# A change to a kernel

A Trainium2 kernel in raw Bass. Each change is traced through the code before it is run; then its result is given, and at the end why.

## The inputs

The reference program's inputs, by name, type and shape:

~~~text
L0_attn_hidden_states: float32 [2, 512, 256]
L0_attn_in_proj_w: float32 [1024, 256]
L0_attn_conv_w: float32 [512, 4]
L0_attn_conv_b: float32 [512]
L0_attn_x_proj_w: float32 [160, 512]
L0_attn_dt_proj_w: float32 [512, 128]
L0_attn_dt_proj_b: float32 [512]
L0_attn_A_log: float32 [512, 16]
L0_attn_D: float32 [512]
L0_attn_out_proj_w: float32 [256, 512]
L0_ffn_gate_w: float32 [64, 256]
L0_ffn_w13: float32 [64, 256, 256]
L0_ffn_w2: float32 [64, 256, 128]
~~~

## The kernel

This version passes the check below. Parts that the changes do not touch are left out, as marked.

~~~python
from contextlib import ExitStack
import concourse.bass as bass
from concourse import mybir
F32 = mybir.dt.float32
BF16 = mybir.dt.bfloat16
I32 = mybir.dt.int32
U32 = mybir.dt.uint32
ALU = mybir.AluOpType
ACT = mybir.ActivationFunctionType
AX = mybir.AxisListType
P = 128
B, L, DM = 2, 512, 256
DI, NS, DC, R = 512, 16, 4, 128
E, K, INTER = 64, 8, 128
T = B * L
NT = T // P
KD = DM // P
DT = DI // P
G = B * DT
UNITS = G * NS
TILES = T * K // P + E
WGU = KD * 2 * INTER
LAG = 3
EPS = 1e-5
C = 2
CW, CB, DTB, DSKIP, ALOG, NPAR = 0, DC, DC + 1, DC + 2, DC + 3, DC + 3 + NS
assert UNITS == P and TILES == 128 and NT == G and L == 512 and DM == 2 * P and 2 * INTER == DM
def program(nc, x, w_in, par, w_x, w_dt, w_out, w_gate, w_moe, out, bc_dram, slot_x, slot_y):
    with ExitStack() as ctx:
        def sb(name, shape, dt=F32):
            return ctx.enter_context(nc.sbuf_tensor(name, shape, dt))
        def sem(name):
            return ctx.enter_context(nc.semaphore(name))
        x_sb = sb("x_sb", [P, NT, DM])
        xT = sb("xT", [P, KD, T])
        win = sb("win", [P, KD, 2 * DI])
        xpad = sb("xpad", [P, B, DT, L + DC - 1])
        u = sb("u", [P, B, DT, L])
        dt_sb = sb("dt_sb", [P, G, L])
        dtu = sb("dtu", [P, G, L])
        bc = sb("bc", [P, NS, 2, L])
        wring = sb("wring", [P, 4, WGU])
        vring = sb("vring", [P, 4, DM])
        prob = sb("prob", [P, NT, E])
        mask = sb("mask", [P, NT, E])
        key = sb("key", [P, NT, E])
        dA = sb("dA", [P, 2, L])
        dbu = sb("dbu", [P, 2, L])
        hc = sb("hc", [P, 2, L])
        wx = sb("wx", [P, DT, R + 3 * 2 * NS])
        parts = sb("parts", [3 * 2 * NS, L], BF16)
        pick = sb("pick", [3 * 2 * NS, 2 * NS], BF16)
        wdt = sb("wdt", [P, DI])
        wout = sb("wout", [P, DT, DM])
        wgate = sb("wgate", [P, KD, E])
        ident = sb("ident", [P, P])
        ones = sb("ones", [P, P])
        tri = sb("tri", [E, E])
        thr = sb("thr", [E, 8])
        tau = sb("tau", [E, TILES])
        pars = sb("pars", [P, DT, NPAR])
        a_neg = sb("a_neg", [P, G, NS])
        a_pos = sb("a_pos", [P, DT, NS])
        d_col = sb("d_col", [P, G, 1])
        dtb2 = sb("dtb2", [P, DT, 1])
        stats = sb("stats", [P, NT, 6])
        mv = sb("mv", [P, NT, 2])
        ve = sb("ve", [P, NT])
        sd = sb("sd", [P, NT])
        rstd = sb("rstd", [P, NT])
        mx = sb("mx", [P, NT])
# ... lines 72 to 81 left out
        upto = sb("upto", [E, 1])
        tile_e = sb("tile_e", [1, TILES], I32)
        xg = sb("xg", [P, 2, 2, DM])
        th = sb("th", [P, 2, INTER])
        gt = sb("gt", [P, INTER])
        hp = sb("hp", [P, L])
        PS = [ctx.enter_context(nc.psum_tensor(f"bank{i}", [P, 512], F32)) for i in range(8)]
        zeros = bc[:, 0:2].rearrange("p a b l -> p (a b l)")
        wflat = wring[0:E].rearrange("p a b -> p (a b)")
        cum, cmp = wflat[:, 0:T], wflat[:, T:T + TILES]
        bcs = dbu
        dtr = hc
# ... lines 94 to 97 left out
        sp_d = dA
        hh = wdt[:].rearrange("p (a i) -> p a i", a=4)
        c8_junk = mask
        rest = hp
        xTs = x_sb[:, 0:2]
        ysb = x_sb[:, 2:6].rearrange("p (a b) d -> p a b d", a=2)
        diag = wring[:].rearrange("p a b -> p (a b)")[:, 0:K * P].rearrange("p (k q) -> p k q", k=K)
        u_g = u[:].rearrange("p b d l -> p (b d) l")
        rows = [xT[:].rearrange("p k t -> p (k t)").rearrange("p (k d) -> p k d", k=K),
                win[:].rearrange("p k e -> p (k e)").rearrange("p (k d) -> p k d", k=K),
                dt_sb[:, 0:DT].rearrange("p g l -> p (g l)").rearrange("p (k d) -> p k d", k=K),
                dtu[:, 0:DT].rearrange("p g l -> p (g l)").rearrange("p (k d) -> p k d", k=K)]
        Y_ACC, ROW, H, XT, GU, YT = PS[0], [PS[1], PS[2]], PS[3], PS[4], [PS[5], PS[6]], PS[7]
        COMB = [PS[4], PS[5]]
        OUT = [PS[6], PS[7], PS[1], PS[2], PS[6], PS[7]]
        ld_x, ld_x1, ld_gate, ld_in, ld_par, ld_wx, ld_wdt, ld_wout = map(
            sem, "ld_x ld_x1 ld_gate ld_in ld_par ld_wx ld_wdt ld_wout".split())
        consts, zset = sem("consts"), sem("zset")
        zeroed = sem("zeroed")
        ln, sd_ready = sem("ln"), sem("sd_ready")
        xt_ps, xt_ready = sem("xt_ps"), sem("xt_ready")
        pe_r, rt, ac_r = sem("pe_r"), sem("rt"), sem("ac_r")
        in_ps, in_ready, in_tap = sem("in_ps"), sem("in_ready"), sem("in_tap")
        conv = [sem(f"conv{d}") for d in range(DT)]
        u_ready = sem("u_ready")
        bc_ps, bc_row, bc_st = map(sem, "bc_ps bc_row bc_st".split())
        bc_ld = [sem(f"bc_ld{q}") for q in range(NS // 4)]
        split, picked = sem("split"), sem("picked")
        row_ps = [sem("row_ps0"), sem("row_ps1")]
        row_ok = [sem("row_ok0"), sem("row_ok1")]
        dr_ps, dr_ready = sem("dr_ps"), sem("dr_ready")
        dt_ps, dt_abs, dt_max = sem("dt_ps"), sem("dt_abs"), sem("dt_max")
        sp_x, sp_ln, sp_v, a_exp, small = map(sem, "sp_x sp_ln sp_v a_exp small".split())
        scat, ld_res = sem("scat"), sem("ld_res")
        dA_ok, dbu_ok, dbv_ok, scan_ok, hc_ok, hp_ok, acc_ok, y_out, yz_ok = map(
            sem, "dA_ok dbu_ok dbv_ok scan_ok hc_ok hp_ok acc_ok y_out yz_ok".split())
        xg_ld = [sem("xg_ld0"), sem("xg_ld1")]
        w_ld, v_ld = [[sem(f"{a}_ld{i}") for i in range(4)] for a in "wv"]
        y_st = [sem("y_st0"), sem("y_st1")]
        t_ok, xc_ok, gu_ok, th_ok, gt_ok, hh_ok, ye_ok, yc_ok = map(
            sem, "t_ok xc_ok gu_ok th_ok gt_ok hh_ok ye_ok yc_ok".split())
        tick = sem("tick")
        g_ld = [sem(f"g_ld{i}") for i in range(4)]
        z_ps, z_ok, c8_ok = map(sem, "z_ps z_ok c8_ok".split())
        dg_ok, cb_ok, cb_out, o_ps, fin, o_st = map(sem, "dg_ok cb_ok cb_out o_ps fin o_st".split())
        x_t = x.rearrange("(t p) d -> p t d", p=P)
        out_t = out.rearrange("(t p) d -> p t d", p=P)
        slot_x_t = slot_x.rearrange("(i j p) d -> i p j d", j=2, p=P)
        slot_y_t = slot_y.rearrange("(i j p) d -> i p j d", j=2, p=P)
        bc_v = bc_dram.rearrange("(c n) l -> c n l", c=2)
        CONSTS = 8
        RT_SUB, RT_PROB, RT_MAX, RT_REP, RT_MASK = 2, 5, 5 + NT, 5 + 2 * NT, 6 + 2 * NT
        RT_CUM0, RT_CUM, RT_NT, RT_BASE, RT_UPTO, RT_POS, RT_CMP, RT_KEY = range(RT_MASK + 1, RT_MASK + 9)
        RT_K8 = RT_KEY + NT
        RT_SLOT, RT_SLOT1, RT_TILE = RT_K8 + 1, RT_K8 + 2, RT_K8 + 3
        SP_STEPS = 5
        G1, GH, G2, G3 = 1, DT - 1, G - 2, G - 1
        QG = NS // 2
        LIGHT = 3 * QG
        V_HEAVY, V_LAST = (GH - G1) * LIGHT, (GH - G1) * LIGHT + 4 * QG
        assert V_LAST + (G2 - GH - 1) * LIGHT == TILES
        ZERO_DMAS = 16
        PARTS = [(0, 2), (2, 4), (4, 5), (5, 6), (6, 7), (7, 8)]
        block = ctx.enter_context(nc.Block())
        def at(t, i):
            return t[:, bass.ds(i, 1)].rearrange("p a l -> p (a l)")
        @block.sync
        def _(sp):
            sp.dma_start(x_sb[:, 0:NT // 2], x_t[:, 0:NT // 2]).then_inc(ld_x, 16)
            sp.dma_start(x_sb[:, NT // 2:NT], x_t[:, NT // 2:NT]).then_inc(ld_x1, 16)
            sp.dma_start(wgate[:], w_gate.rearrange("(k p) e -> p k e", p=P)).then_inc(ld_gate, 16)
            sp.dma_start(win[:], w_in.rearrange("(k p) e -> p k e", p=P)).then_inc(ld_in, 16)
            sp.dma_start(pars[:], par.rearrange("(t p) n -> p t n", p=P)).then_inc(ld_par, 16)
            sp.wait_ge(zset, 1)
            n = TILES * P // ZERO_DMAS
            for i in range(ZERO_DMAS):
                sp.dma_start(slot_x[i * n:(i + 1) * n].rearrange("(p r) d -> p (r d)", p=P), zeros).then_inc(zeroed, 16)
                if i == 0:
                    sp.dma_start(wx[:], w_x.rearrange("(t p) n -> p t n", p=P)).then_inc(ld_wx, 16)
                    sp.dma_start(wdt[:], w_dt).then_inc(ld_wdt, 16)
                    sp.dma_start(wout[:], w_out.rearrange("(t p) n -> p t n", p=P)).then_inc(ld_wout, 16)
            sp.wait_ge(bc_row, 1)
            sp.dma_start(bc_dram, bcs[0:2 * NS, 0]).then_inc(bc_st, 16)
            sp.wait_ge(bc_st, 16)
            sp.wait_ge(zeroed, 16 * ZERO_DMAS)
            sp.wait_ge(rt, RT_CUM)
            for q in range(NS // 4):
                for c in range(2):
                    sp.dma_start(bc[:, 4 * q:4 * q + 4, c], bc_v[c, 4 * q:4 * q + 4].partition_broadcast(P)).then_inc(bc_ld[q], 16)
            sp.wait_ge(rt, RT_TILE)
            for j in range(2):
                sp.sem_inc(y_st[j], 16)
            for s_ in [w_ld[3]] + v_ld[1:]:
                sp.sem_inc(s_, 16)
            def load_w(v, j, wait=True):
                e = sp.value_load(tile_e[0:1, bass.ds(v, 1)], min_val=0, max_val=E - 1)
                if wait:
                    sp.wait_ge(gu_ok, v - 2 + C)
                sp.dma_start(wring[:, j], w_moe[bass.ds(e, 1), :, 0:WGU].rearrange("a p n -> p (a n)")).then_inc(w_ld[j], 16)
            def load_v(v, j):
                e = sp.value_load(tile_e[0:1, bass.ds(v, 1)], min_val=0, max_val=E - 1)
                sp.wait_ge(ye_ok, v + C)
                sp.dma_start(vring[:, j], w_moe[bass.ds(e, 1), :, WGU:WGU + DM].rearrange("a p n -> p (a n)")).then_inc(v_ld[j], 16)
            def load_x(i, j):
                sp.dma_start(xg[:, j], slot_x_t[bass.ds(i, 1)].rearrange("a p j d -> p (a j) d")).then_inc(xg_ld[j], 16)
            def store_y(i, j):
                sp.dma_start(slot_y_t[bass.ds(i, 1)].rearrange("a p j d -> p (a j) d"), ysb[:, j]).then_inc(y_st[j], 16)
            load_w(0, 0, False)
            load_w(1, 1, False)
            sp.wait_ge(scat, 16 * NT * K)
            load_x(0, 0)
            load_x(1, 1)
            def quad(Q, last=False):
                for i in range(4):
                    load_v(4 * Q + i, i)
                    if not last or i < 2:
                        load_w(4 * Q + 2 + i, (2 + i) % 4)
                    if i % 2 and not last:
                        sp.wait_ge(t_ok, 4 * Q + i + 1)
                        load_x(2 * Q + 2 + i // 2, i // 2)
                    if i % 2:
                        sp.wait_ge(yc_ok, 4 * Q + i + 1 + C)
                        store_y(2 * Q + i // 2, i // 2)
            with sp.Fori(0, TILES // 4 - 1) as Q:
                quad(Q)
            quad(TILES // 4 - 1, last=True)
            sp.wait_ge(yc_ok, TILES + 2 + C)
            store_y(TILES // 2, 0)
            sp.wait_ge(gu_ok, TILES + C)
            for j in range(2):
                sp.wait_ge(y_st[j], 16 * (TILES // 4) + 16 + (16 if j == 0 else 0))
            sp.dma_start(x_sb[:], x_t).then_inc(ld_res, 16)
            for i, (t0, t1) in enumerate(PARTS):
                sp.wait_ge(fin, i + 1)
                sp.dma_start(out_t[:, t0:t1], x_sb[:, t0:t1]).then_inc(o_st, 16)
            sp.wait_ge(o_st, 16 * len(PARTS))
        @block.gpsimd
        def _(pool):
            nc.gpsimd.memset(zeros, 0.0).then_inc(zset, 1)
            nc.gpsimd.memset(ones[:], 1.0).then_inc(consts, 1)
            nc.gpsimd.memset(xpad[:, :, :, 0:DC - 1], 0.0).then_inc(consts, 1)
            nc.gpsimd.iota(thr[:], [[P, 8]], base=0, channel_multiplier=0,
                           allow_small_or_imprecise_dtypes=True).then_inc(consts, 1)
            nc.gpsimd.iota(tau[:], [[1, TILES]], base=0, channel_multiplier=0,
                           allow_small_or_imprecise_dtypes=True).then_inc(consts, 1)
            nc.gpsimd.memset(wring[:, 3], 0.0).then_inc(consts, 1)
            nc.gpsimd.memset(vring[:], 0.0).then_inc(consts, 1)
            pool.wait_ge(consts, 6)
            nc.gpsimd.affine_select(out=ident[:], in_=ones[:], compare_op=ALU.is_equal, fill=0.0, base=0,
                                    pattern=[[-1, P]], channel_multiplier=1).then_inc(consts, 1)
            nc.gpsimd.affine_select(out=tri[:], in_=ones[0:E, 0:E], compare_op=ALU.is_gt, fill=0.0, base=0,
                                    pattern=[[1, E]], channel_multiplier=-1).then_inc(consts, 1)
            pool.wait_ge(consts, CONSTS)
            pool.wait_ge(rt, RT_SLOT)
            pool.wait_ge(zeroed, 16 * ZERO_DMAS)
            for t in range(NT):
                for k in range(K):
                    pool.indirect_dma_start(
                        slot_x, bass.IndirectOffsetOnAxis(ap=slot[:, t * K + k:t * K + k + 1], axis=0),
                        x_sb[:, t, :], None).then_inc(scat, 16)
            def spread_u(g, n, j):
                pool.wait_ge(scan_ok, g * NS + n + C - 1)
                pool.sem_inc(tick, 1)
                nc.gpsimd.tensor_tensor(dbu[:, j], at(dtu, g), bc[:, bass.ds(n, 1), 0].rearrange(
                    "p a l -> p (a l)"), ALU.mult).then_inc(dbu_ok, 1)
            def add_pair(r):
                pool.wait_ge(hc_ok, G1 * NS + 2 * r + 2 + C)
                pool.wait_ge(acc_ok, G1 * NS + 2 * r + C)
                nc.gpsimd.tensor_tensor(hp[:], hc[:, 0], hc[:, 1], ALU.add).then_inc(hp_ok, 1)
            def pair(g, q):
                spread_u(g, 2 * q, 0)
                add_pair((g - G1) * QG + q - 1)
                spread_u(g, 2 * q + 1, 1)
            with pool.Fori(G1, DT) as g:
                with pool.Fori(0, QG) as q:
# ... lines 273 to 277 left out
            add_pair((G2 - G1) * QG - 1)
            pool.wait_ge(y_st[0], 16 * (TILES // 4 + 1) + 16)
            pool.wait_ge(y_st[1], 16 * (TILES // 4) + 16)
            pool.wait_ge(z_ps, G)
            pool.wait_ge(dA_ok, DT * NS)
            pool.wait_ge(dbu_ok, (DT - 1) * NS)
            pool.wait_ge(dbv_ok, NS)
            for t in range(NT):
                if t >= 4:
                    pool.wait_ge(cb_ok, K * (t - 2))
                for k in range(K):
                    pool.indirect_dma_start(
                        rows[t % 4][:, k, :], None, slot_y,
                        bass.IndirectOffsetOnAxis(ap=slot_r[:, t * K + k:t * K + k + 1], axis=0)).then_inc(g_ld[t % 4], 16)
        @block.vector
        def _(dve):
            def conv_block(d):
                dve.wait_ge(in_ready, 2 * d + 2)
                dve.wait_ge(in_tap, 2 * d + 2)
                for j in range(DC - 1):
                    if j:
                        dve.wait_ge(conv[d], j)
                    nc.vector.scalar_tensor_tensor(u[:, :, d], xpad[:, :, d, j:j + L], pars[:, d, CW + j:CW + j + 1],
                                                   u[:, :, d], ALU.mult, ALU.add).then_inc(conv[d], 1)
# ... lines 302 to 338 left out
            dve.wait_ge(ld_par, 16)
            dve.wait_ge(consts, CONSTS)
            conv_block(0)
            dve.wait_ge(pe_r, 2)
# ... lines 343 to 368 left out
            dve.wait_ge(pe_r, 5)
            nc.vector.tensor_scalar(tile_e[:], PS[4][0:1, P:P + TILES], float(E - 1), None, ALU.min).then_inc(rt, 1)
            for d in range(1, DT):
                conv_block(d)
# ... lines 373 to 389 left out
            def over_zero(g):
                dve.wait_ge(dt_abs, g + 1)
                nc.vector.tensor_scalar(dt_sb[:, g], PS[4 + g % 4][:], dtb2[:, g % DT], 0.0, ALU.add, ALU.max).then_inc(dt_max, 1)
# ... lines 393 to 410 left out
            dve.wait_ge(sp_v, SP_STEPS * G)
            for s_ in (scan_ok, hc_ok, hh_ok):
                dve.sem_inc(s_, C)
            dve.sem_inc(y_out, 1)
            def spread_u(g, n, j):
                dve.wait_ge(scan_ok, g * NS + n + C - 1)
                nc.vector.tensor_tensor(dbu[:, j], at(dtu, g), bc[:, bass.ds(n, 1), 0].rearrange("p a l -> p (a l)"),
                                        ALU.mult).then_inc(dbv_ok, 1)
            def scan(g, n, j):
                s = g * NS + n
                dve.wait_ge(dA_ok, s + 1)
                dve.wait_ge(hc_ok, s + C)
                nc.vector.tensor_tensor_scan(H[:], dA[:, j], dbu[:, j], 0.0, ALU.mult, ALU.add).then_inc(scan_ok, 1)
            def times_c(g, n, j, alone=True):
                s = g * NS + n
                if alone:
                    dve.wait_ge(acc_ok, s + C - 1)
                dve.wait_ge(scan_ok, s + C + 1)
                nc.vector.tensor_tensor(hc[:, j], H[:], bc[:, bass.ds(n, 1), 1].rearrange("p a l -> p (a l)"),
                                        ALU.mult).then_inc(hc_ok, 1)
            def finish_group(g):
                dve.wait_ge(acc_ok, (g + 1) * NS + C)
                nc.vector.scalar_tensor_tensor(at(u_g, g), at(u_g, g), at(d_col, g), Y_ACC[:], ALU.mult, ALU.add).then_inc(y_out, 1)
                dve.wait_ge(y_out, g + 2)
                nc.vector.tensor_tensor(at(u_g, g), at(u_g, g), at(z_sb, g), ALU.mult).then_inc(yz_ok, 1)
            def hidden(v, j4):
                j, w = (j4 + 1) % 2, (j4 + 3) % 4
                dve.wait_ge(th_ok, v + 1)
                dve.wait_ge(hh_ok, v + C)
                nc.vector.scalar_tensor_tensor(gt[:], th[:, j], 1.0, GU[j][:, 0:INTER], ALU.add, ALU.mult).then_inc(gt_ok, 1)
                dve.wait_ge(ye_ok, v - 1 + C)
                dve.wait_ge(gt_ok, v + 1)
                nc.vector.scalar_tensor_tensor(hh[:, w], gt[:], 0.5, GU[j][:, INTER:2 * INTER],
                                               ALU.mult, ALU.mult).then_inc(hh_ok, 1)
            def pair0(g, q, count, after=None):
                for j in range(2):
                    n = 2 * q + j
                    dve.wait_ge(dbv_ok, count + n + 1)
                    scan(g, n, j)
                    if j == 0 or after is None:
                        spread_u(g, n + 1, 1 - j)
                    elif len(after):
                        spread_u(after[0], 0, 0)
                    times_c(g, n, j)
# ... lines 455 to 462 left out
            pair0(0, QG - 1, 0, ())
            def unit(g, q, j, tiles, weights, ready=True):
                n, r = 2 * q + j, (g - G1) * QG + q
                dve.wait_ge(dbu_ok, (g - G1) * NS + n + 1)
                scan(g, n, j)
                hidden(*tiles[0])
                if j == 0:
                    dve.wait_ge(hp_ok, r + 1)
                times_c(g, n, j, False)
                if len(tiles) == 2:
                    hidden(*tiles[1])
                for i, k in enumerate(weights):
                    nc.vector.scalar_tensor_tensor(
                        c8_junk[:, 2 * j + i], at(key, q), k8[:, bass.ds(q, 1), bass.ds(k, 1)].rearrange("p a b -> p (a b)"),
                        at(prob, q), ALU.is_equal, ALU.mult,
                        accum_out=c8[:, bass.ds(q, 1), bass.ds(k, 1)].rearrange("p a b -> p (a b)")).then_inc(c8_ok, 1)
            def light(g, v, weights):
                for c in range(4):
                    unit(g, c, 0, [(v + 3 * c, 3 * c % 4), (v + 3 * c + 1, (3 * c + 1) % 4)], weights[0])
                    unit(g, c, 1, [(v + 3 * c + 2, (3 * c + 2) % 4)], weights[1])
                    if c == 0:
                        finish_group(g - 1)
                for c in range(4, QG):
                    unit(g, c, 0, [(v + 3 * c, 3 * c % 4), (v + 3 * c + 1, (3 * c + 1) % 4)], weights[0])
                    unit(g, c, 1, [(v + 3 * c + 2, (3 * c + 2) % 4)], weights[1])
            def row_c(m):
                dve.wait_ge(row_ps[1], m + 1)
                dve.wait_ge(hc_ok, (DT - 1) * NS + m + 1 + C)
                nc.vector.tensor_copy(bc[:, bass.ds(m, 1), 1].rearrange("p a l -> p (a l)"), ROW[1][:]).then_inc(row_ok[1], 1)
            def heavy(q, rows):
                v = V_HEAVY + 4 * q
                for j in range(2):
                    unit(GH, q, j, [(v + 2 * j, 2 * j), (v + 2 * j + 1, 2 * j + 1)], (4 + 2 * j, 5 + 2 * j))
                    if rows:
                        row_c(2 * q + j - 4)
            dve.wait_ge(z_ok, G)
            with dve.Fori(G1, GH) as g:
                light(g, (g - G1) * LIGHT, [((g - G1) * 2,), ((g - G1) * 2 + 1,)])
            heavy(0, False)
            finish_group(GH - 1)
            heavy(1, False)
            with dve.Fori(2, QG) as q:
                heavy(q, True)
            for m in range(NS - 4, NS):
                row_c(m)
# ... lines 508 to 510 left out
            def add_out(i):
                t0, t1 = PARTS[i]
                dve.wait_ge(cb_out, t1 + 2)
                dve.wait_ge(o_ps, i + 1)
                xo = x_sb[:, t0:t1].rearrange("p t d -> p (t d)")
                nc.vector.tensor_tensor(xo, xo, OUT[i][:, 0:(t1 - t0) * DM], ALU.add).then_inc(fin, 1)
            spread_u(G2, 0, 0)
            dve.wait_ge(hp_ok, (G2 - G1) * QG + 1)
# ... lines 519 to 535 left out
        def _(act):
            act.wait_ge(ln, 2 * NT + 1)
            nc.scalar.activation(sd[:], ve[:], ACT.Sqrt).then_inc(sd_ready, 1)
            for h in range(2):
                act.wait_ge(xt_ps, 2 * h + 2)
                nc.scalar.copy(xT[:, 1, h * 512:(h + 1) * 512], PS[2 * h + 1][:]).then_inc(xt_ready, 1)
            act.wait_ge(ld_par, 16)
            nc.scalar.activation(a_pos[:], pars[:, :, ALOG:ALOG + NS], ACT.Exp).then_inc(a_exp, 1)
            act.wait_ge(rt, RT_SUB)
            nc.scalar.activation(prob[:], prob[:], ACT.Exp).then_inc(ac_r, 1)
            act.wait_ge(consts, CONSTS)
            for i in range(G):
                d, b = i // B, i % B
                act.wait_ge(in_ps, i + 1)
                nc.scalar.copy(xpad[:, b, d, DC - 1:], PS[i % 4][:]).then_inc(in_ready, 1)
                nc.scalar.activation(u[:, b, d], PS[i % 4][:], ACT.Copy, scale=pars[:, d, CW + DC - 1:CW + DC]).then_inc(in_tap, 1)
            for d in range(DT):
                act.wait_ge(conv[d], DC - 1)
                nc.scalar.activation(u[:, :, d], u[:, :, d], ACT.Silu, bias=pars[:, d, CB:CB + 1]).then_inc(u_ready, 1)
            for b in range(B):
                act.wait_ge(bc_ps, b + 1)
                if b == 0:
                    nc.scalar.copy(bcs[0:2 * NS, b], PS[2][0:2 * NS, :]).then_inc(bc_row, 1)
                else:
                    nc.scalar.copy(parts[:], PS[3][0:3 * 2 * NS, :]).then_inc(split, 1)
            for b in range(B):
                act.wait_ge(dr_ps, b + 1)
                nc.scalar.copy(dtr[:, b], PS[b][:]).then_inc(dr_ready, 1)
            act.wait_ge(small, 5)
            for g in range(G):
                act.wait_ge(dt_ps, g + 1)
                nc.scalar.activation(sp_e[:, g], PS[4 + g % 4][:], ACT.Abs, bias=dtb2[:, g % DT]).then_inc(dt_abs, 1)
                act.wait_ge(dt_abs, g + 1)
                nc.scalar.activation(sp_e[:, g], sp_e[:, g], ACT.Exp, scale=-1.0).then_inc(sp_x, 1)
            for g in range(G):
                act.wait_ge(sp_x, g + 1)
                nc.scalar.activation(sp_l[:, g], sp_e[:, g], ACT.Ln, bias=1.0).then_inc(sp_ln, 1)
            act.wait_ge(sp_v, SP_STEPS * G)
            for s_ in (xc_ok, yc_ok):
                act.sem_inc(s_, C)
            def decay(g, n, j):
                act.wait_ge(scan_ok, g * NS + n + C - 1)
                act.sem_inc(tick, 1)
                nc.scalar.activation(dA[:, j], at(dt_sb, g), ACT.Exp, scale=a_neg[:, bass.ds(g, 1), bass.ds(n, 1)].rearrange(
                    "p a l -> p (a l)")).then_inc(dA_ok, 1)
            for i in range(G + 1):
                if i < G:
                    for j in range(2):
                        decay(0, 2 * i + j, j)
                if i > 0:
                    act.wait_ge(z_ps, i)
                    nc.scalar.copy(z_sb[:, i - 1], PS[4 + (i - 1) % DT][:]).then_inc(z_ok, 1)
            def tile_slot(v, Q, j4):
                j, i = j4 % 2, j4 // 2
                act.wait_ge(t_ok, v + 1)
                act.wait_ge(gu_ok, v + C)
                nc.scalar.copy(xTs[:, j], XT[:, 0:DM]).then_inc(xc_ok, 1)
                act.wait_ge(gu_ok, v + C + 1)
                act.wait_ge(hh_ok, v + C - 1)
                nc.scalar.activation(th[:, 1 - j], GU[1 - j][:, 0:INTER], ACT.Tanh, scale=0.5).then_inc(th_ok, 1)
                act.wait_ge(ye_ok, v + C + 1)
                if j == 0:
                    act.wait_ge(y_st[i], Q * 16 + 16)
                nc.scalar.copy(ysb[:, i, j], YT[:, 0:DM]).then_inc(yc_ok, 1)
            def row_b(m):
                act.wait_ge(row_ps[0], m + 1)
                act.wait_ge(dbu_ok, (DT - 1 - G1) * NS + m + 1)
                act.sem_inc(tick, 1)
                nc.scalar.copy(bc[:, bass.ds(m, 1), 0].rearrange("p a l -> p (a l)"), ROW[0][:]).then_inc(row_ok[0], 1)
            def light(g, Q):
                with act.Fori(0, 2) as h:
                    for m in range(12):
                        if m % 3 != 1:
                            decay(g, 8 * h + 2 * (m // 3) + m % 3 // 2, m % 3 // 2)
                        R = Q + 3 * h + m // 4
                        tile_slot(4 * R + m % 4, R, m % 4)
            def heavy(q, rows):
                for j4 in range(4):
                    if j4 % 2 == 0:
                        decay(GH, 2 * q + j4 // 2, j4 // 2)
                    elif rows:
                        row_b(2 * q + j4 // 2 - 4)
                    tile_slot(V_HEAVY + 4 * q + j4, V_HEAVY // 4 + q, j4)
            with act.Fori(G1, GH) as g:
                light(g, (g - G1) * (LIGHT // 4))
            with act.Fori(0, 2) as q:
                heavy(q, False)
            with act.Fori(2, QG) as q:
                heavy(q, True)
            for m in range(NS - 4, NS):
                row_b(m)
            with act.Fori(GH + 1, G2) as g:
                light(g, (g - GH - 1) * (LIGHT // 4) + V_LAST // 4)
            for j in range(2):
                decay(G2, j, j)
            for j in range(2):
                act.wait_ge(ye_ok, TILES + j + C + 1)
                if j == 0:
                    act.wait_ge(y_st[0], (TILES // 4) * 16 + 16)
                nc.scalar.copy(ysb[:, 0, j], YT[:, 0:DM]).then_inc(yc_ok, 1)
            act.wait_ge(c8_ok, NT * K)
            with act.Fori(1, NS // 4 + 1) as q:
                for j in range(2):
                    decay(G2, 2 * q + j, j)
            def summed(t):
                act.wait_ge(cb_ok, t * K + K + K)
                nc.scalar.copy(x_sb[:, t], COMB[t % 2][:, 0:DM]).then_inc(cb_out, 1)
            for t in range(NT):
                for i in range(4):
                    s = 4 * (t + 2) + i + 2
                    if s < 2 * NS:
                        decay(G2 + s // NS, s % NS, s % 2)
# ... lines 648 to 652 left out
            summed(NT - 1)
        @block.tensor
        def _(pe):
            pe.wait_ge(consts, CONSTS)
            for h in range(2):
                pe.wait_ge(ln, 2 * NT + 2 + (h + 1) * NT // 2)
                for k in range(KD):
                    for t in range(NT // 2):
                        mm = nc.tensor.transpose(PS[2 * h + k][:, t * P:(t + 1) * P],
                                                 x_sb[:, h * NT // 2 + t, k * P:(k + 1) * P], ident[:])
                    mm.then_inc(xt_ps, 1)
            pe.wait_ge(xt_ready, 4)
            pe.wait_ge(ld_gate, 16)
            for t in range(NT):
                for k in range(KD):
                    mm = nc.tensor.matmul(PS[4][:, t * E:(t + 1) * E], xT[:, k, t * P:(t + 1) * P], wgate[:, k],
                                          start=(k == 0), stop=(k == KD - 1))
            mm.then_inc(pe_r, 1)
            pe.wait_ge(ld_in, 16)
            def project_in(i):
                d, b = i // B, i % B
                if i >= 4:
                    pe.wait_ge(in_tap, i - 3)
                for k in range(KD):
                    mm = nc.tensor.matmul(PS[i % 4][:], win[:, k, d * P:(d + 1) * P], xT[:, k, b * L:(b + 1) * L],
                                          start=(k == 0), stop=(k == KD - 1))
                mm.then_inc(in_ps, 1)
# ... lines 680 to 682 left out
            for t in range(NT):
                mm = nc.tensor.transpose(PS[5 + t // 4][0:E, t % 4 * P:(t % 4 + 1) * P], mask[:, t], ident[:])
            mm.then_inc(pe_r, 1)
            project_in(4)
            pe.wait_ge(rt, RT_NT)
            nc.tensor.matmul(PS[4][0:E, 0:1], tri[:], n_tile[:], start=True, stop=True).then_inc(pe_r, 1)
            project_in(5)
            pe.wait_ge(rt, RT_POS)
            for t in range(NT):
                mm = nc.tensor.transpose(PS[7][:, t * E:(t + 1) * E], cum[:, t * P:(t + 1) * P], ident[0:E, 0:E])
            mm.then_inc(pe_r, 1)
            pe.wait_ge(rt, RT_CMP)
            nc.tensor.matmul(PS[4][0:1, P:P + TILES], ones[0:E, 0:1], cmp, start=True, stop=True).then_inc(pe_r, 1)
            project_in(6)
            project_in(7)
            pe.wait_ge(ld_wx, 16)
            pe.wait_ge(in_tap, G)
            for k in range(DT):
                pe.wait_ge(u_ready, k + 1)
                for b in range(B):
                    mm = nc.tensor.matmul(PS[2 + b][0:3 * 2 * NS], wx[:, k, R:], u[:, b, k], start=(k == 0), stop=(k == DT - 1))
                    if k == DT - 1:
                        mm.then_inc(bc_ps, 1)
                for b in range(B):
                    mm = nc.tensor.matmul(PS[b][:], wx[:, k, 0:R], u[:, b, k], start=(k == 0), stop=(k == DT - 1))
                    if k == DT - 1:
                        mm.then_inc(dr_ps, 1)
            pe.wait_ge(ld_wdt, 16)
            pe.wait_ge(rt, RT_TILE)
            for g in range(G):
                pe.wait_ge(dr_ready, g // DT + 1)
                if g >= 4:
                    pe.wait_ge(dt_max, g - 3)
                nc.tensor.matmul(PS[4 + g % 4][:], wdt[:, g % DT * P:(g % DT + 1) * P], dtr[:, g // DT],
                                 start=True, stop=True).then_inc(dt_ps, 1)
            pe.wait_ge(dt_max, G)
            for s_ in (gu_ok, acc_ok, ye_ok):
                pe.sem_inc(s_, C)
            pe.sem_inc(cb_ok, K)
            for c in range(2):
                pe.sem_inc(row_ok[c], 1)
            pe.sem_inc(cb_out, 2)
            def sum_states(g, n, j, first):
                pe.wait_ge(hc_ok, g * NS + n + C + 1)
                if first:
                    pe.wait_ge(y_out, g + 1)
                nc.tensor.matmul(Y_ACC[:], ident[:], hc[:, j], start=first, stop=True, skip_group_check=True).then_inc(acc_ok, 1)
            for i in range(G):
                d, b = i % DT, i // DT
                if i < G - 1:
                    sum_states(0, 2 * i, 0, i == 0)
                if i >= 4:
                    pe.wait_ge(z_ok, i - 3)
                for k in range(KD):
                    mm = nc.tensor.matmul(PS[4 + d][:], win[:, k, DI + d * P:DI + (d + 1) * P], xT[:, k, b * L:(b + 1) * L],
                                          start=(k == 0), stop=(k == KD - 1))
                mm.then_inc(z_ps, 1)
                if i < G - 1:
                    sum_states(0, 2 * i + 1, 1, False)
            pe.wait_ge(z_ok, G)
            def tile_slot(v, Q, j4):
                j = j4 % 2
                if j == 0:
                    pe.wait_ge(xg_ld[j4 // 2], Q * 16 + 16)
                pe.wait_ge(xc_ok, v + C)
                for k in range(KD):
                    mm = nc.tensor.transpose(XT[:, k * P:(k + 1) * P], xg[:, j4 // 2, j, k * P:(k + 1) * P], ident[:])
                mm.then_inc(t_ok, 1)
                w = (j4 + 3) % 4
                pe.wait_ge(w_ld[w], Q * 16 + 16)
                pe.wait_ge(hh_ok, v + C - 1)
                for half in range(2):
                    for k in range(KD):
                        mm = nc.tensor.matmul(GU[1 - j][:, half * P:(half + 1) * P],
                                              wring[:, w, k * 2 * P + half * P:k * 2 * P + (half + 1) * P],
                                              xTs[:, 1 - j, k * P:(k + 1) * P], start=(k == 0), stop=(k == KD - 1))
                mm.then_inc(gu_ok, 1)
                down(v, (j4 + 1) % 4, Q)
            def down(v, w, Q):
                pe.wait_ge(v_ld[w], Q * 16 + 16)
                pe.wait_ge(hh_ok, v - 1 + C)
                pe.wait_ge(yc_ok, v + C)
                nc.tensor.matmul(YT[:, 0:DM], hh[:, w], vring[:, w], start=True, stop=True).then_inc(ye_ok, 1)
            def sum_pair(r, g=None):
                pe.wait_ge(hp_ok, r + 2)
                if g is not None:
                    pe.wait_ge(y_out, g + 1)
                nc.tensor.matmul(Y_ACC[:], ident[:], hp[:], start=(g is not None), stop=True,
                                 skip_group_check=True).then_inc(acc_ok, 2)
            def row(c, m):
                pe.wait_ge(row_ok[c], m + 1)
                nc.tensor.matmul(ROW[c][:], pick[:, bass.ds(c * NS + m, 1)].broadcast_to([3 * 2 * NS, P]), parts[:],
                                 start=True, stop=True).then_inc(row_ps[c], 1)
            def light(g, Q):
                for m in range(LIGHT):
                    R = Q + m // 4
                    tile_slot(4 * R + m % 4, R, m % 4)
                    if m % 3 == 1:
                        sum_pair((g - G1) * QG + m // 3 - 1, g if m // 3 == 1 else None)
            def heavy(q, first, rows):
                for j4 in range(4):
                    tile_slot(V_HEAVY + 4 * q + j4, V_HEAVY // 4 + q, j4)
                    if j4 == 1:
                        sum_pair((GH - G1) * QG + q - 1, GH if first else None)
                    if rows:
                        row(j4 % 2, 2 * q + j4 // 2 - 4)
            with pe.Fori(G1, GH) as g:
                light(g, (g - G1) * (LIGHT // 4))
            heavy(0, False, False)
            heavy(1, True, False)
            with pe.Fori(2, QG) as q:
                heavy(q, False, True)
            for m in range(NS - 4, NS):
                row(0, m)
                row(1, m)
            with pe.Fori(GH + 1, G2) as g:
                light(g, (g - GH - 1) * (LIGHT // 4) + V_LAST // 4)
            sum_pair((G2 - G1) * QG - 1)
            for j in range(2):
                down(TILES + j, 1 + j, TILES // 4)
            pe.wait_ge(xc_ok, TILES + C)
            def combine(t, ks):
                if ks[0] == 0:
                    pe.wait_ge(cb_out, t + 1)
                    nc.tensor.matmul(COMB[t % 2][:, 0:DM], ident[:], x_sb[:, t], start=True, stop=False)
                    pe.wait_ge(g_ld[t % 4], (t // 4 + 1) * 16 * K)
                for k in ks:
                    pe.wait_ge(dg_ok, t * K + k + 1)
                    nc.tensor.matmul(COMB[t % 2][:, 0:DM], diag[:, k], rows[t % 4][:, k], start=False,
                                     stop=(k == K - 1)).then_inc(cb_ok, 1)
            def project_out(i, ks):
                for t in range(*PARTS[i]):
                    b, c = t // (L // P), t % (L // P)
                    for k in ks:
                        mm = nc.tensor.matmul(OUT[i][:, (t - PARTS[i][0]) * DM:(t - PARTS[i][0] + 1) * DM],
                                              u[:, b, k, c * P:(c + 1) * P], wout[:, k], start=(k == 0), stop=(k == DT - 1))
                if ks[-1] == DT - 1:
                    mm.then_inc(o_ps, 1)
            for n in range(NS // 2):
                sum_states(G2, n, n % 2, n == 0)
            pe.wait_ge(ld_res, 16)
            pe.wait_ge(ld_wout, 16)
            for s in range(NS // 2, 2 * NS):
                n, i = s % NS, s % 4
                sum_states(G2 + s // NS, n, n % 2, n == 0)
                combine(s // 4 - 2, (2 * i, 2 * i + 1))
                if s - NS in (8, 10):
                    pe.wait_ge(yz_ok, DT)
# ... lines 831 to 844 left out
def kernel(**inputs):
# ... lines 846 to 848 left out
    a = {k: np.asarray(v) for k, v in inputs.items()}
    x = a["L0_attn_hidden_states"].reshape(T, DM)
    par = np.concatenate([a["L0_attn_conv_w"], a["L0_attn_conv_b"][:, None], a["L0_attn_dt_proj_b"][:, None],
                          a["L0_attn_D"][:, None], a["L0_attn_A_log"]], axis=1)
    w_x = a["L0_attn_x_proj_w"].T
    w13 = a["L0_ffn_w13"].transpose(0, 2, 1)
    w13 = w13.reshape(E, KD, P, 2 * INTER).transpose(0, 2, 1, 3).reshape(E, P, KD * 2 * INTER)
    w_moe = np.concatenate([w13, a["L0_ffn_w2"].transpose(0, 2, 1)], axis=2)
    arrays = {
        "x": x, "w_in": a["L0_attn_in_proj_w"].T, "par": par, "w_x": np.concatenate([w_x[:, 0:R]] + 3 * [w_x[:, R:]], axis=1),
        "w_dt": a["L0_attn_dt_proj_w"].T, "w_out": a["L0_attn_out_proj_w"].T, "w_gate": a["L0_ffn_gate_w"].T,
        "w_moe": w_moe,
    }
    arrays = {k: np.ascontiguousarray(v) for k, v in arrays.items()}
    nc = bacc.Bacc("TRN2", target_bir_lowering=False, num_devices=1)
    args = [nc.dram_tensor(k, v.shape, F32, kind="ExternalInput").ap() for k, v in arrays.items()]
    out = nc.dram_tensor("out", (T, DM), F32, kind="ExternalOutput").ap()
    bc_dram = nc.dram_tensor("bc_dram", (2 * NS, L), F32).ap()
    slot_x = nc.dram_tensor("slot_x", (TILES * P, DM), F32).ap()
    slot_y = nc.dram_tensor("slot_y", ((TILES + 2) * P, DM), F32).ap()
    program(nc, *args, out, bc_dram, slot_x, slot_y)
    r = run(nc, [arrays], core_ids=[0])
    return r.results[0]["out"].reshape(B, L, DM)
~~~

## The check

Each version is built for the chip and then run in the instruction-level simulator with its race detector on. The run must end, and the outputs must be finite and agree with the reference within bounds. A version can fail by a data race, a semaphore race, a deadlock, NaN or inf, wrong values, a read of memory that it has not written, or a refusal by the build. The simulator fills memory that was never written with NaN and refuses most reads of bytes that still belong to an earlier tile. The race detector takes semaphore waits and drains, with what follows from them, as order. Queue order serves between TensorE's matmuls and transposes, except in the row-tile case below; on another engine it does not order a compute instruction's write after an earlier compute instruction's read, whatever the distance. It also counts as data races, when nothing orders them, two engines on one PSUM bank and 32-partition quadrant, reads included; two matmuls from different row tiles of one tiling mode into one bank and quadrant; and two Pool instructions in which different Q7 cores both read or both write the same 16 partitions, the cores being counted from each operand's start partition. A wait on an engine's compute instruction covers its earlier compute instructions. Most reads of SBUF or PSUM bytes last written under another tensor's name are refused, padding included.

## Change 1, to the kernel above

~~~diff
--- before.py
+++ after.py
@@ -20,6 +20,7 @@
 UNITS = G * NS
 TILES = T * K // P + E
 WGU = KD * 2 * INTER
+WCOL = WGU + DM
 LAG = 3
 EPS = 1e-5
 C = 2
@@ -39,8 +40,7 @@
         dt_sb = sb("dt_sb", [P, G, L])
         dtu = sb("dtu", [P, G, L])
         bc = sb("bc", [P, NS, 2, L])
-        wring = sb("wring", [P, 4, WGU])
-        vring = sb("vring", [P, 4, DM])
+        wring = sb("wring", [P, 4, WCOL])
         prob = sb("prob", [P, NT, E])
         mask = sb("mask", [P, NT, E])
         key = sb("key", [P, NT, E])
@@ -132,7 +132,7 @@
         dA_ok, dbu_ok, dbv_ok, scan_ok, hc_ok, hp_ok, acc_ok, y_out, yz_ok = map(
             sem, "dA_ok dbu_ok dbv_ok scan_ok hc_ok hp_ok acc_ok y_out yz_ok".split())
         xg_ld = [sem("xg_ld0"), sem("xg_ld1")]
-        w_ld, v_ld = [[sem(f"{a}_ld{i}") for i in range(4)] for a in "wv"]
+        w_ld = [sem(f"w_ld{i}") for i in range(4)]
         y_st = [sem("y_st0"), sem("y_st1")]
         t_ok, xc_ok, gu_ok, th_ok, gt_ok, hh_ok, ye_ok, yc_ok = map(
             sem, "t_ok xc_ok gu_ok th_ok gt_ok hh_ok ye_ok yc_ok".split())
@@ -187,31 +187,24 @@
             sp.wait_ge(rt, RT_TILE)
             for j in range(2):
                 sp.sem_inc(y_st[j], 16)
-            for s_ in [w_ld[3]] + v_ld[1:]:
-                sp.sem_inc(s_, 16)
+            sp.sem_inc(w_ld[3], 16)
             def load_w(v, j, wait=True):
                 e = sp.value_load(tile_e[0:1, bass.ds(v, 1)], min_val=0, max_val=E - 1)
                 if wait:
-                    sp.wait_ge(gu_ok, v - 2 + C)
-                sp.dma_start(wring[:, j], w_moe[bass.ds(e, 1), :, 0:WGU].rearrange("a p n -> p (a n)")).then_inc(w_ld[j], 16)
-            def load_v(v, j):
-                e = sp.value_load(tile_e[0:1, bass.ds(v, 1)], min_val=0, max_val=E - 1)
-                sp.wait_ge(ye_ok, v + C)
-                sp.dma_start(vring[:, j], w_moe[bass.ds(e, 1), :, WGU:WGU + DM].rearrange("a p n -> p (a n)")).then_inc(v_ld[j], 16)
+                    sp.wait_ge(ye_ok, v + C)
+                sp.dma_start(wring[:, j], w_moe[bass.ds(e, 1)].rearrange("a p n -> p (a n)")).then_inc(w_ld[j], 16)
             def load_x(i, j):
                 sp.dma_start(xg[:, j], slot_x_t[bass.ds(i, 1)].rearrange("a p j d -> p (a j) d")).then_inc(xg_ld[j], 16)
             def store_y(i, j):
                 sp.dma_start(slot_y_t[bass.ds(i, 1)].rearrange("a p j d -> p (a j) d"), ysb[:, j]).then_inc(y_st[j], 16)
             load_w(0, 0, False)
-            load_w(1, 1, False)
             sp.wait_ge(scat, 16 * NT * K)
             load_x(0, 0)
             load_x(1, 1)
             def quad(Q, last=False):
                 for i in range(4):
-                    load_v(4 * Q + i, i)
                     if not last or i < 2:
-                        load_w(4 * Q + 2 + i, (2 + i) % 4)
+                        load_w(4 * Q + 1 + i, (1 + i) % 4)
                     if i % 2 and not last:
                         sp.wait_ge(t_ok, 4 * Q + i + 1)
                         load_x(2 * Q + 2 + i // 2, i // 2)
@@ -240,8 +233,8 @@
                            allow_small_or_imprecise_dtypes=True).then_inc(consts, 1)
             nc.gpsimd.iota(tau[:], [[1, TILES]], base=0, channel_multiplier=0,
                            allow_small_or_imprecise_dtypes=True).then_inc(consts, 1)
-            nc.gpsimd.memset(wring[:, 3], 0.0).then_inc(consts, 1)
-            nc.gpsimd.memset(vring[:], 0.0).then_inc(consts, 1)
+            nc.gpsimd.memset(wring[:, 1, WGU:], 0.0).then_inc(consts, 1)
+            nc.gpsimd.memset(wring[:, 2:4], 0.0).then_inc(consts, 1)
             pool.wait_ge(consts, 6)
             nc.gpsimd.affine_select(out=ident[:], in_=ones[:], compare_op=ALU.is_equal, fill=0.0, base=0,
                                     pattern=[[-1, P]], channel_multiplier=1).then_inc(consts, 1)
@@ -587,16 +580,16 @@
                     nc.scalar.copy(z_sb[:, i - 1], PS[4 + (i - 1) % DT][:]).then_inc(z_ok, 1)
             def tile_slot(v, Q, j4):
                 j, i = j4 % 2, j4 // 2
+                act.wait_ge(ye_ok, v + C + 1)
+                if j == 0:
+                    act.wait_ge(y_st[i], Q * 16 + 16)
+                nc.scalar.copy(ysb[:, i, j], YT[:, 0:DM]).then_inc(yc_ok, 1)
                 act.wait_ge(t_ok, v + 1)
                 act.wait_ge(gu_ok, v + C)
                 nc.scalar.copy(xTs[:, j], XT[:, 0:DM]).then_inc(xc_ok, 1)
                 act.wait_ge(gu_ok, v + C + 1)
                 act.wait_ge(hh_ok, v + C - 1)
                 nc.scalar.activation(th[:, 1 - j], GU[1 - j][:, 0:INTER], ACT.Tanh, scale=0.5).then_inc(th_ok, 1)
-                act.wait_ge(ye_ok, v + C + 1)
-                if j == 0:
-                    act.wait_ge(y_st[i], Q * 16 + 16)
-                nc.scalar.copy(ysb[:, i, j], YT[:, 0:DM]).then_inc(yc_ok, 1)
             def row_b(m):
                 act.wait_ge(row_ps[0], m + 1)
                 act.wait_ge(dbu_ok, (DT - 1 - G1) * NS + m + 1)
@@ -616,6 +609,7 @@
                     elif rows:
                         row_b(2 * q + j4 // 2 - 4)
                     tile_slot(V_HEAVY + 4 * q + j4, V_HEAVY // 4 + q, j4)
+            act.wait_ge(scat, 16 * NT * K)
             with act.Fori(G1, GH) as g:
                 light(g, (g - G1) * (LIGHT // 4))
             with act.Fori(0, 2) as q:
@@ -742,6 +736,7 @@
             pe.wait_ge(z_ok, G)
             def tile_slot(v, Q, j4):
                 j = j4 % 2
+                down(v, (j4 + 1) % 4)
                 if j == 0:
                     pe.wait_ge(xg_ld[j4 // 2], Q * 16 + 16)
                 pe.wait_ge(xc_ok, v + C)
@@ -757,12 +752,10 @@
                                               wring[:, w, k * 2 * P + half * P:k * 2 * P + (half + 1) * P],
                                               xTs[:, 1 - j, k * P:(k + 1) * P], start=(k == 0), stop=(k == KD - 1))
                 mm.then_inc(gu_ok, 1)
-                down(v, (j4 + 1) % 4, Q)
-            def down(v, w, Q):
-                pe.wait_ge(v_ld[w], Q * 16 + 16)
+            def down(v, w):
                 pe.wait_ge(hh_ok, v - 1 + C)
                 pe.wait_ge(yc_ok, v + C)
-                nc.tensor.matmul(YT[:, 0:DM], hh[:, w], vring[:, w], start=True, stop=True).then_inc(ye_ok, 1)
+                nc.tensor.matmul(YT[:, 0:DM], hh[:, w], wring[:, w, WGU:], start=True, stop=True).then_inc(ye_ok, 1)
             def sum_pair(r, g=None):
                 pe.wait_ge(hp_ok, r + 2)
                 if g is not None:
@@ -799,7 +792,7 @@
                 light(g, (g - GH - 1) * (LIGHT // 4) + V_LAST // 4)
             sum_pair((G2 - G1) * QG - 1)
             for j in range(2):
-                down(TILES + j, 1 + j, TILES // 4)
+                down(TILES + j, 1 + j)
             pe.wait_ge(xc_ok, TILES + C)
             def combine(t, ks):
                 if ks[0] == 0:
~~~

### Trace

1. Hunks, in order.
   - `WCOL = WGU + DM` = 768. `wring` becomes [P,4,768] and `vring` is removed.
   - The `v_ld` semaphores are removed; `w_ld` stays.
   - SP: only `w_ld[3]` is primed. `load_w` waits on `ye_ok >= v + C` and moves all 768 columns. `load_v` and the early `load_w(1,1)` are gone. `quad` loads tile 4Q+1+i.
   - Pool: memsets now cover `wring[:,1,WGU:]` and `wring[:,2:4]`.
   - ACT: the YT to `ysb` copy moves to the head of the slot, and a `scat` wait is added.
   - PE: `down` moves to the head of the slot, loses its load wait and reads `wring[:,w,WGU:]`. The tail calls lose an argument.

2. Space and shapes. The old rings take 4*512 + 4*256 = 3072 floats, and the new one takes 4*768 = 3072, so there is no growth. The DMA is [P,768] to [P,768], matching `w_moe`'s 512+256 columns. The moving operand is [128,256] fp32, written to `YT[:,0:DM]`, half a bank.

3. Aliases. `cum, cmp` occupy flat columns 0..1151 of partitions 0..63. Slot 1 is flat 768..1535 and its V part is 1280..1535. Does the routing data destroy the zeros that `down(0)` reads? It ends at 1151, so it does not. `diag` is flat 0..1023, which covers slot 0 with its V part (512..767) and the first 256 columns of slot 1; it is taken up in step 9. Lines 94 to 97 (further aliases) are left out and are not guessed at.

4. First trips and initial bytes. Pool increments `consts` for ones, xpad, thr, tau and two memsets = 6, then for two selects = 8. `pool.wait_ge(consts, 6)` and `CONSTS = 8` still agree. PE waits for 8 at its start.
   - Slot 0: `down(0)` reads w=1 (zero V) and hh[1], which is `wdt` data and finite. Gate-up reads `wring[:,3]` (zeros).
   - Slot 1: `down(1)` reads slot 2's zeros. Gate-up reads slot 0, with `w_ld[0] >= 16`, met by `load_w(0)`.
   - Slot 2: `down(2)` reads slot 3's zeros and the hh[3] that `hidden(0)` wrote.
   - Slot 3: `down(3)` reads slot 0 and hh[0], both tile 0.
   The early `load_w(0,0,False)` overwrites flat 0..767. SP has passed `rt >= RT_TILE`, and the last routing step follows `pe_r >= 5`, so PE's reads of `cum` and `cmp` are complete.

5. Does `load_w` overwrite weights still in use? Slot v%4 held tile v-4. Its gate-up ran in slot v-3 and its down is `down(v-1)`. `ye_ok >= v + C` means downs 0..v-1 are complete, and the gate-up was earlier on PE. For v=1, `load_w(1,1)` waits for 3, so `down(0)` has read the zeros. For v=3 it waits for 5, after `down(2)`. For v=64 it waits for 66, so `down(63)` on tile 60 is complete. Closed.

6. Who makes `down` wait for V now that `v_ld` is gone? `down(v)` uses tile v-3, whose gate-up ran in slot v-2 behind `pe.wait_ge(w_ld[w], Q * 16 + 16)`. One DMA carries both parts. Counts: at slot 4Q, w=3, the priming 16 plus Q loads (tiles 3, 7, .., 4Q-1) give 16Q+16. At slot 4Q+1, w=0 has Q+1 loads. w=1 and w=2 also have Q+1. The next DMA on a given semaphore is issued only after a down later than that wait, so increments from two loads cannot mix, which is the hazard the Trainium skill's DMA page describes for shared semaphores.

7. Is a load missing at the end? In the last quad, Q=31, the guard `i < 2` now loads 125 and 126, and tile 127 is not loaded. Slot 127's gate-up handles tile 126, and the final downs 128 and 129 handle tiles 125 and 126. `slot_y` has 130 tiles, offset by 3, so tile 127 never has an output in the old kernel either. Routing needs at most 64+63 = 127 tiles (0..126), since 64 experts add less than one tile of padding each. Nothing reads tile 127's weights.

8. Deadlock. PE slot v: `down(v)` needs `hidden(v-2)` and ACT copy v-1; transpose v needs `xc` of v-1; gate-up needs `hidden(v-2)` and `load_w(v-1)`, which waits for `down(v-2)`. ACT slot v first needs `down(v)`, which is now PE's first operation there, then the transpose, then the gate-up. The two orders agree. SP at quad Q, i=1: `down(4Q+1)`, then transposes through 4Q+1, then copies through 4Q+1, then a store. Gate-up at slot 4Q+3 needs tile 4Q+2, issued right after the `down(4Q+1)` wait and before the other two. Gate-up at slot 4Q+4 needs tile 4Q+3, issued at i=2 after waits that only concern slots up to 4Q+2. `load_x` for quad Q+1 has a wait of its own only for transposes of quad Q, and stands behind SP's earlier waits for downs and copies of that quad. ACT at slot 4Q waits for `y_st[0]` = 16Q+16, a store whose conditions end at slot 4Q-3. PE's `sum_pair` placement is unchanged, and the relocated `down` asks DVE for no more than the gate-up did. No cycle appears. The ACT `scat` wait needs 1024, and Pool issues 64 scatters behind `rt` and `zeroed`, neither of which needs ACT's group-1 work.

9. What did the moved operations cover before?
   - `ysb` is `x_sb[:,2:6]`, which the scatters read. The copy used to follow `t_ok`, hence `xg_ld` and `scat`. Copy 0 now precedes `t_ok`, and `act.wait_ge(scat, 16 * NT * K)` ahead of the loops restores the order at the full count.
   - YT is PS[7], used by the z projections. PE's `z_ok >= G` precedes slot 0.
   - `yc_ok` of slot v no longer covers ACT's read of `GU[1-j]`. PE rewrites that bank two slots later, after `hh_ok` for a hidden that waited on `th_ok`. At the tail COMB[1] is PS[5], read by th(127) and hidden(127). `down(129)` waits on `hh_ok >= 128 + C`, so both are complete.
   - `diag` against slot 0's V: the last reader is `down(127)`. It now precedes gate-up 127 on PE, whose `gu_ok` leads to `th_ok` and `hidden(127)` on DVE. ACT's tail work follows its own waits on `ye_ok` and `gu_ok` in slot 127, so `down(127)` is covered. `down(128)` reads flat 1280..1535, clear of `diag`. The lines that write `diag` are left out; its position in the tail is inferred.
   - The residual load into `x_sb` waits for `yc_ok` TILES+2+C, covering xc(127) and all `ysb` copies. `y_st[0]` totals 16+32*16+16 = 544, the waited value.

10. Values. `hidden` fills `hh[:, (v-1)%4]` after `ye_ok >= v-1+C`, that is after `down(v-2)` read tile v-5. Indices for tile, V slot and `ysb` are unchanged, so results match the earlier version.

11. Weighing. No fault was found. The riskiest new access is the early `ysb` copy over `x_sb` while scatters may be in flight, closed by the added ACT wait on `scat`. Next is the V part under `diag`, closed by ACT's `ye_ok` wait for `down(127)`. What remains is the unseen alias and tail lines. The forecast is a pass.

Verdict before the run: it passes the check (chance of passing: 90 in 100).

### Result

The version passed the check.

## Why change 1 passed

A near version failed with a data race:

~~~text
RaceCondition: Single-core race (core 0)
WRITE(x_sb) without proper synchronization with prior op READ(x_sb) that updates scat to 384, but this WRITE only waited on scat >= 0. The prior op is SDMA packets on SWDGE queue 0 (qPoolDynamic) engines 0,1,2,3,4,5,6,7,8,9,10,11,12,13,14,15 (#23 on engine 0).
Prior Instruction I-379 :  PL DMACopy out=[dt.float32@slot_x_set:[[256, 16384], [1, 256]]] in=[dt.float32@x_sb_set+512:[[2048, 128], [1, 256]], dt.uint32@slot_set+23:[[64, 128], [1, 1]], R[Pool_last_index_377]] queue=qPoolDynamic mode=Copy oob_is_err=True cce_op=AluOpType.bypass single_packet=False ant_dge_precooked=False  update:S[scat]+=16
[cut]
~~~

From that version to this one:

~~~diff
--- before.py
+++ after.py
@@ -610,4 +610,5 @@
                         row_b(2 * q + j4 // 2 - 4)
                     tile_slot(V_HEAVY + 4 * q + j4, V_HEAVY // 4 + q, j4)
+            act.wait_ge(scat, 16 * NT * K)
             with act.Fori(G1, GH) as g:
                 light(g, (g - G1) * (LIGHT // 4))
~~~

The easiest place to break is the move of `nc.scalar.copy(ysb[:, i, j], YT[:, 0:DM])` to the head of ACT's `tile_slot`. `ysb` is `x_sb[:, 2:6]`, which the Pool scatters read. Before the change, copy 0 followed `act.wait_ge(t_ok, v + 1)`. That transpose waited on `xg_ld`, whose load SP issued after `sp.wait_ge(scat, 16 * NT * K)`, so the scatters were covered. At the head of the slot, copy 0 has only `ye_ok` and the wait on `y_st[0]`, which SP's priming increment meets before SP waits on `scat`, and `down(0)` needs neither `xg` nor `scat`. The new `act.wait_ge(scat, 16 * NT * K)`, 1024 in all, restores the order.

The near version lacks only that line. Its message names a scatter reading `x_sb_set+512`, which is token tile 2, with `slot_set+23`. That is t=2, k=7, the 24th scatter, so `scat` reaches 384. The write waited on `scat >= 0`. It is likely the first copy into `ysb[:, 0, 0]`, which is `x_sb[:, 2]`; the writing instruction is cut from the message.

The rule comes from the check and the message: a compute instruction's overwrite must be ordered after an earlier DMA's read through semaphore waits or drains, with what follows from them.

The merged load holds too. `load_w(v)` waits for `ye_ok >= v + C`, so the last `down` on the old tile is complete. The `w_ld` wait of the earlier gate-up also covers the V part that `down` reads later.

The trace in hindsight. The forecast was right. Step 9 decided it: it saw that copy 0 now precedes `t_ok` and that the added ACT wait on `scat` at the full count replaces the lost order. Steps 5 to 8 recount correctly: `ye_ok` 66 for tile 64, 16Q+16 on each `w_ld`, tiles 125 and 126 loaded last, and at most 127 tiles needed. The 544 for `y_st[0]` also holds.

Step 3 left unseen aliases open, and step 9 inferred where `diag` is written, from lines left out. The pass settles in the simulator that neither trips this check. It settles nothing about the chip.

To carry over. When a write is moved ahead of a semaphore wait, list every order that wait carried indirectly, including asynchronous DMA reads of a buffer the destination aliases, and find the line that now supplies each one.
